# A change to a kernel

A Trainium2 kernel in Tile. Each change is traced through the code before it is run; then its result is given, and at the end why.

## The inputs

From the reference program:

~~~python
kernel_name = 'mk_adj_resnorm_d2_adj_1024_1dfe27'
def setup_inputs(seed: int = 0):
    np.random.seed(seed)
    _w = jnp.asarray
    def _rec_inputs():
        import jax
        import jax.numpy as jnp
        _gk = jax.random.key(seed)
        x = 7.22e-05 + 1 * jax.random.normal(jax.random.fold_in(_gk, 1), (2708, 1024), jnp.float32)
        _a = jax.random.bernoulli(jax.random.fold_in(_gk, 2), 0.00295421, (2708, 2708))
        _a = jnp.logical_or(_a, jnp.swapaxes(_a, -1, -2))
        _a = jnp.logical_or(_a, jnp.eye(2708, dtype=bool))
        adj = _a.astype(jnp.int32)
        return x, adj
    x, adj = _rec_inputs()
    def _L0_gnn_setup():
        import jax, jax.numpy as jnp
        import numpy as np
        N, D, O = (8192, 1024, 1024)
        key = jax.random.key(seed)
        ks = jax.random.split(key, 6)
        s = 1.0 / np.sqrt(D)
        x = jax.random.normal(ks[0], (N, D), dtype=jnp.float32)
        adj = jax.random.randint(ks[1], (N, N), 0, 2, dtype=jnp.int32)
        Wf = jax.random.normal(ks[2], (D, D), dtype=jnp.float32) * s
        Wg = jax.random.normal(ks[3], (D, D), dtype=jnp.float32) * s
        W = jax.random.normal(ks[4], (D, O), dtype=jnp.float32) * s
        bf = jnp.zeros((D,), dtype=jnp.float32)
        bg = jnp.zeros((D,), dtype=jnp.float32)
        bW = jnp.zeros((O,), dtype=jnp.float32)
        return {'x': x, 'adj': adj, 'Wf': Wf, 'bf': bf, 'Wg': Wg, 'bg': bg, 'W': W, 'bW': bW}
    _L0_gnn_all = _L0_gnn_setup()
    _L0_gnn_in = {k: v for k, v in _L0_gnn_all.items() if k in ('Wf', 'bf', 'Wg', 'bg', 'W', 'bW', )}
    del _L0_gnn_all
    def _L1_gnn_setup():
        import jax, jax.numpy as jnp
        import numpy as np
        N = 8192
        F_IN = 1024
        F_OUT = 1024
        ALPHA = 0.2
        NEG_INF = -9000000000000000.0
        key = jax.random.key(seed)
        k0, k1, k2, k3, k4 = jax.random.split(key, 5)
        input = jax.random.normal(k0, (N, F_IN), dtype=jnp.float32)
        W = jax.random.normal(k1, (F_IN, F_OUT), dtype=jnp.float32) * np.sqrt(2.0 / (F_IN + F_OUT)).astype(np.float32)
        a1 = jax.random.normal(k2, (F_OUT, 1), dtype=jnp.float32) * 0.05
        a2 = jax.random.normal(k3, (F_OUT, 1), dtype=jnp.float32) * 0.05
        adj = jax.random.randint(k4, (N, N), 0, 2, dtype=jnp.int32)
        return {'input': input, 'adj': adj, 'W': W, 'a1': a1, 'a2': a2}
    _L1_gnn_all = _L1_gnn_setup()
    _L1_gnn_in = {k: v for k, v in _L1_gnn_all.items() if k in ('W', 'a1', 'a2', )}
    del _L1_gnn_all
    return {
        "x": x,
        "adj": adj,
        "L0_gnn_Wf": _L0_gnn_in["Wf"],
        "L0_gnn_bf": _L0_gnn_in["bf"],
        "L0_gnn_Wg": _L0_gnn_in["Wg"],
        "L0_gnn_bg": _L0_gnn_in["bg"],
        "L0_gnn_W": _L0_gnn_in["W"],
        "L0_gnn_bW": _L0_gnn_in["bW"],
        "L1_gnn_W": _L1_gnn_in["W"],
        "L1_gnn_a1": _L1_gnn_in["a1"],
        "L1_gnn_a2": _L1_gnn_in["a2"],
    }
~~~

## The kernel

This version passes the check below. Parts that the changes do not touch are left out, as marked.

~~~python
from contextlib import ExitStack
import concourse.bass as bass
import concourse.tile as tile
from concourse import mybir
from concourse.masks import make_identity
from concourse._compat import with_exitstack
F32 = mybir.dt.float32
BF16 = mybir.dt.bfloat16
I32 = mybir.dt.int32
AF = mybir.ActivationFunctionType
ALU = mybir.AluOpType
AX = mybir.AxisListType
# ... lines 13 to 43 left out
class InOrder:
    def __init__(self, tc, engine):
        self.tc, self.engine, self.last = tc, engine, None
    def __getattr__(self, name):
        op = getattr(self.engine, name)
        def run(*args, **kwargs):
            made = self.tc.keep_in_program_order(op(*args, **kwargs))
            if self.last is not None:
# ... lines 52 to 80 left out
def listed_path(ctx, tc, x, adj, Wf, bf, Wg, bg, W, bW, W1, a1, a2, out):
    nc = tc.nc
    P = 128
    N, D = x.shape
    KC = D // P
    H = D // 512
    TW = D + 4
    NB = (N + P - 1) // P
    nsize = [min(P, N - P * b) for b in range(NB)]
    NG = (N + 31) // 32
    nrows = [32] + [P] * (NB - 1)
# ... lines 92 to 95 left out
    Q = 4
    assert len(TILES) == NG == 4 * NB - 3 and max(TILES) <= QT
    R0, R1 = 20, 33
    covers = lambda r: next(g for g in range(1, NG + 1, 4) if sum(TILES[:g]) >= r)
    NSL0 = covers(R1)
    pe, dve, act, pool, sp = (InOrder(tc, e) for e in (nc.tensor, nc.vector, nc.scalar, nc.gpsimd, nc.sync))
    const = ctx.enter_context(tc.tile_pool(name="const", bufs=1))
    small = ctx.enter_context(tc.tile_pool(name="small", bufs=3))
    dram = ctx.enter_context(tc.tile_pool(name="dram", bufs=1, space=bass.MemoryType.DRAM))
    ps_t = ctx.enter_context(tc.tile_pool(name="ps_t", bufs=2, space=bass.MemoryType.PSUM))
    ps_m = ctx.enter_context(tc.tile_pool(name="ps_m", bufs=2, space=bass.MemoryType.PSUM))
    ps_s = ctx.enter_context(tc.tile_pool(name="ps_s", bufs=1, space=bass.MemoryType.PSUM))
# ... lines 108 to 110 left out
    ident = const.tile([P, P], F32, name="ident")
    make_identity(nc, ident)
# ... lines 113 to 117 left out
    rep = const.tile([P, Q, 32], F32, name="rep")
    quad = const.tile([P, Q], F32, name="quad")
    nc.gpsimd.memset(quad, 0.0)
    for q in range(Q):
        rows = slice(32 * q, 32 * q + 32)
        nc.gpsimd.tensor_copy(stack[rows], ident[rows, rows])
        nc.gpsimd.memset(quad[rows, q:q + 1], 1.0)
    for q in range(Q):
        nc.gpsimd.tensor_copy(rep[:, q, :], stack)
    rep = rep.rearrange("p q i -> p (q i)")
# ... lines 128 to 142 left out
    def gather(engine, dst, table, idx, rows=N):
        return engine.indirect_dma_start(
            out=dst, out_offset=None, in_=table,
            in_offset=bass.IndirectOffsetOnAxis(ap=idx, axis=0), bounds_check=rows - 1, oob_is_err=False)
    wm = ctx.enter_context(tc.tile_pool(name="wm", bufs=1))
    M = wm.tile([P, KC, D], F32, name="M")
    rb = wm.tile([P, D], F32, name="rb")
    u1b = wm.tile([P, D], F32, name="u1b")
    u2b = wm.tile([P, D], F32, name="u2b")
    NSEG, SEG = 20, 136
    NCL = QT + 1
    with tc.tile_pool(name="pre", bufs=1) as pre:
# ... lines 155 to 191 left out
        def fill_highs():
# ... lines 193 to 195 left out
            for n, a, b in BLOCKS:
                for k, (g0, g1) in ((0, a), (2, b)):
# ... lines 198 to 200 left out
                    else:
                        for i, g in enumerate((g0, g1)):
                            nc.gpsimd.memset(h[:, at:at + 1, k + i:k + i + 1], float(g))
                at += n
        with tc.tile_pool(name="adjp", bufs=3) as adjp, tc.tile_pool(name="cands", bufs=2) as cands, \
                tc.tile_pool(name="wt", bufs=1) as wt, tc.tile_pool(name="stage", bufs=3) as stage:
            def row_parts(rest, dst):
                for i in range(3):
                    t = pre.tile([1, 512], BF16, name="part", bufs=2)
                    nc.gpsimd.tensor_copy(t, rest)
                    nc.gpsimd.dma_start(dst[i:i + 1], t)
# ... lines 212 to 222 left out
            def load_weights(upto):
                while len(loaded) < min(upto, len(order)):
                    w, k = order[len(loaded)]
                    t = stage.tile([P, D], F32, name="rows")
                    act.dma_start(t, w[k * P:(k + 1) * P, :])
                    loaded.append(t)
            at = iter(range(len(order)))
            def turned(dst):
                n = next(at)
                load_weights(n + 3)
                t = loaded[n]
                for k0 in range(0, KC, 4):
                    pt = ps_t.tile([P, 4, P], F32, name="pt")
                    for i in range(4):
                        pe.transpose(pt[:, i, :], t[:, (k0 + i) * P:(k0 + i + 1) * P], ident)
                    act.copy(dst[:, k0:k0 + 4, :], pt)
            def weights():
# ... lines 240 to 243 left out
                def m_product(k, h):
                    pm = ps_m.tile([P, H, 512], F32, name="pm")
# ... lines 246 to 248 left out
                    late.append(lambda: act.copy(M[:, k, h * 512:(h + 1) * 512], pm[:, 0, :]))
                def c_product(h):
                    half = slice(h * 512, (h + 1) * 512)
                    pm = ps_m.tile([P, H, 512], F32, name="pm")
# ... lines 253 to 257 left out
                    def take():
                        crow = pre.tile([1, 512], F32, name="rest", bufs=3)
                        act.copy(crow, pm[0:1, 0, :])
                        act.copy(rb[64:128, half], pm[64:128, 0, :])
                        for q in range(2):
                            act.copy(rb[32 * q:32 * q + 32, half], pm[64 + 32 * q:96 + 32 * q, 0, :])
                        row_parts(crow, c3[:, half])
                    late.append(take)
                def u_product(h, wT):
                    half = slice(h * 512, (h + 1) * 512)
                    pm = ps_m.tile([P, H, 512], F32, name="pm")
# ... lines 269 to 272 left out
                    def take():
                        for j, u in enumerate((u1b, u2b)):
                            mine, other = 64 * j, 64 - 64 * j
                            act.copy(u[mine:mine + 64, half], pm[mine:mine + 64, 0, :])
                            for q in (0, 32):
                                act.copy(u[other + q:other + q + 32, half], pm[mine + q:mine + q + 32, 0, :])
                    late.append(take)
                four = pre.tile([32, P], F32, name="four")
                for i, v in enumerate((bg, bf, a1, a2)):
# ... lines 282 to 287 left out
                pt = ps_t.tile([P, 4, P], F32, name="pt")
                pe.transpose(pt[:, 0, :32], four, ident[:32, :32])
                act.copy(cols.rearrange("p v k -> p (v k)"), pt[:, 0, :32])
                yield
                WgT[1] = half_tile()
                for k in range(KC):
# ... lines 294 to 298 left out
                    if k in (2, 5):
                        half = slice(k // 3 * 512, k // 3 * 512 + 512)
# ... lines 301 to 303 left out
                    yield
# ... lines 305 to 309 left out
                pt = ps_t.tile([P, 4, P], F32, name="pt")
                pe.matmul(pt[:, 0, 0:1], ones.to_broadcast([P, P]), t1, start=True, stop=True)
                act.copy(s0, pt[:, 0, 0:1])
                yield
                W1T = None
                for k in range(KC):
# ... lines 316 to 320 left out
                    yield
                flush()
                c_product(1)
                yield
# ... lines 325 to 329 left out
                yield
                flush()
                u_product(1, W1T)
                yield
                flush()
            def lists(b):
# ... lines 336 to 340 left out
                for cut in ([slice(0, 10 * SEG), slice(10 * SEG, N)] if b == 0 else [slice(0, N)]):
# ... lines 342 to 357 left out
            def keep_lists(b):
                n = nsize[b]
                act.activation(PL[:n, b], L[:n, b].rearrange("p (t q) -> p q t", q=Q), AF.Relu,
                                     scale=-1.0, bias=none[:n])
                act.dma_start(LD.rearrange("(n q) t -> n (q t)", q=Q)[b * P:b * P + n, :],
                                    PL[:n, b].rearrange("p q t -> p (q t)"))
            steps = weights()
            for b in range(NB):
# ... lines 366 to 370 left out
                if b > 0:
                    next(steps, None)
            for b in range(NB - 3, NB):
                keep_lists(b)
            for _ in steps:
# ... lines 376 to 385 left out
        pt = ps_t.tile([P, 4, P], F32, name="pt")
        pe.matmul(pt[:, 0, :NCL], lower, sumb[:, 0, :], start=True, stop=False)
        pe.matmul(pt[:, 0, :NCL], onesb, sumb[:, 1, :], start=False, stop=True)
        same = pre.tile([P, NB, NB], F32, name="same")
        nc.vector.tensor_tensor(same, bc(cls, 2, [P, NB, NB]), bc(cls, 1, [P, NB, NB]), op=ALU.is_equal)
# ... lines 391 to 405 left out
        act.activation(low4[:, :, 0, :], low, AF.Copy, scale=part4)
# ... lines 407 to 412 left out
        pt = ps_t.tile([P, 4, P], F32, name="pt")
# ... lines 414 to 419 left out
        pt = ps_t.tile([P, 4, P], F32, name="pt")
        pe.matmul(pt[:, 0, :NG], rep[:64], at64, start=True, stop=True)
        nc.vector.tensor_scalar(ids[:32, 0:1], pt[:32, 0, 0:1], 0.25, None, op0=ALU.mult)
        nc.vector.tensor_scalar(idq, pt[:, 0, :NG], qcol, None, op0=ALU.add)
        for q in range(Q):
            rows = slice(32 * q, 32 * q + 32)
            nc.vector.tensor_scalar(ids[rows, 1:], pt[rows, 0, 1:NG].rearrange("p (b g) -> p g b", g=Q)[:, q, :],
# ... lines 427 to 434 left out
    def turn(rows, n, dst, halves=False):
        pts = []
        for k0 in range(0, KC, 4):
            pt = ps_t.tile([P, 4, P], F32, name="pt")
            at = slice(64, 64 + n) if halves and k0 and n < P else slice(0, n)
            for k in range(4):
                pe.transpose(pt[:, k, :n], rows[at, (k0 + k) * P:(k0 + k + 1) * P], ident[at, at])
            pts.append(pt)
        yield
        for k0, pt in zip(range(0, KC, 4), pts):
            if halves and k0 and n == P:
                for a, b in ((0, 64), (64, 0)):
                    act.copy(dst[:, k0:k0 + 4, a:a + 64], pt[:, :, b:b + 64])
            else:
                act.copy(dst[:, k0:k0 + 4, :n], pt[:, :, :n])
    def product(n, xT, w, row=None):
        pm = ps_m.tile([P, H, 512], F32, name="pm")
        for h in range(H):
            half_product(pm, h, n, xT, w, row)
        return pm
    def half_product(pm, h, n, xT, w, row=None):
        c = slice(h * 512, (h + 1) * 512)
        if row is not None:
            pe.matmul(pm[:n, h, :], ones3[row:row + 3, :n], rows3[row:row + 3, c], start=True, stop=False)
        for k in range(KC):
            pe.matmul(pm[:n, h, :], xT[:, k, :n], w[:, k, c],
                      start=(row is None and k == 0), stop=(k == KC - 1))
    def two_products(n, xT, w, row=None):
        halves = [ps_m.tile([P, H, 512], F32, name="pm") for h in range(H)]
        for h in range(H):
            half_product(halves[h], h, n, xT, w, row)
        return halves
    def split_product(xT, w, parts, row=None, pm=None):
        pm = ps_m.tile([P, H, 512], F32, name="pm") if pm is None else pm
        for h in range(H):
            c = slice(h * 512, (h + 1) * 512)
            if row is not None:
                pe.matmul(pm[:32, h, :], ones3[row:row + 3, :32], rows3[row:row + 3, c], start=True, stop=False)
            for k in range(KC // Q):
                for p in range(Q):
                    i = p * KC // Q + k
                    pe.matmul(pm[32 * p:32 * p + 32, h, :], xT[:, i, :32], w[:, i, c],
                              start=(k == 0 and (row is None or p > 0)), stop=(k + 1 == KC // Q))
        yield
        act.copy(parts, flat(pm))
        yield
        pm = ps_m.tile([P, H, 512], F32, name="pm")
        for h in range(H):
            pe.matmul(pm[:, h, :], rep, parts[:, h * 512:(h + 1) * 512], start=True, stop=True)
        return pm
    def whole(steps):
        while True:
            try:
                next(steps)
# ... lines 489 to 495 left out
    def norm(z, n, made=None):
        st = small.tile([P, H, 6], F32, name="bst")
        mv = small.tile([P, 2], F32, name="mv")
        for h in range(H):
            if made is not None:
                made(h)
            dve.bn_stats(st[:n, h, :], z[:n, h * 512:(h + 1) * 512])
        dve.bn_aggr(mv[:n], st[:n])
        var, r, t = (small.tile([P, 1], F32, name=s) for s in ("var", "rstd", "newton"))
        dve.tensor_scalar(var[:n], mv[:n, 1:2], EPS, None, op0=ALU.add)
        ri, ti = r.bitcast(I32), t.bitcast(I32)
        dve.tensor_scalar(ti[:n], var.bitcast(I32)[:n], 1, None, op0=ALU.logical_shift_right)
        dve.tensor_scalar(ri[:n], ti[:n], -1.0, float(0x5F3759DF), op0=ALU.mult, op1=ALU.add)
        for _ in range(3):
# ... lines 510 to 512 left out
        sh = small.tile([P, 1], F32, name="sh")
        dve.tensor_scalar(sh[:n], mv[:n, 0:1], r[:n], -1.0, op0=ALU.mult, op1=ALU.mult)
        yield
        act.activation(z[:n, :D], z[:n, :D], AF.Identity, bias=sh[:n], scale=r[:n])
    MOST = max(sum(TILES[g] for g in gs) for gs in groups)
    HALF = max(sum(TILES[g] for g in gs[k:k + 2]) for gs in groups for k in (0, 2))
    class Unit:
        pass
    def cut(most, turns, order):
        units, at = [], 0
        for i, b in enumerate(order):
            u = Unit()
            u.b, u.gs, u.at = b, groups[b], at
            u.G, u.T, u.n = len(u.gs), max(TILES[g] for g in u.gs), nrows[b]
            u.tiles = [(k, g, t) for k, g in enumerate(u.gs) for t in range(TILES[g])]
            u.col = {(k, t): m for m, (k, g, t) in enumerate(u.tiles)}
            u.tiles.sort(key=lambda m: (m[0] // turns, m[2]))
            u.sc = scores[i % 2][:, :u.G, :u.T]
            assert len(u.tiles) <= min(most, MOST)
            at += len(u.tiles)
            units.append(u)
        return units
    class Layer:
        def __init__(self, units, rings, width, table, stp, flight=None):
            self.flight, self.issued = flight, []
            self.units, self.table, self.width, self.stp = units, table, width, stp
            self.first = {g: i for i, g in enumerate(g for u in units for g in u.gs)}
            self.slots = [(t, i) for t in rings for i in range(t.shape[1])]
            self.count = len(self.slots)
            self.order = [(u, g, t) for u in units for _, g, t in u.tiles]
            assert all(self.first[g] < NSL0 for _, g, _ in self.order[:self.count])
            self.next, self.free, self.most = 0, set(), len(self.order)
        def rows(self, m):
            t, k = self.slots[m % self.count]
            return t[:, k, :self.width]
        def gathers(self):
            while self.next < min(self.most, len(self.order)) and (self.next < self.count or self.next - self.count in self.free):
                u, g, t = self.order[self.next]
                idx = SL[:, g, t:t + 1] if self.next >= self.count else SL0[:, self.first[g], t:t + 1]
                made = gather(pool, self.rows(self.next), self.table, idx)
                if self.flight is not None:
# ... lines 554 to 558 left out
                    self.issued.append(made.ins.name)
                self.next += 1
        def soft(self, u):
            sc, shape = u.sc, [P, u.G, u.T]
            mq = small.tile([P, Q], F32, name="mq")
            dve.tensor_reduce(mq[:, :u.G], sc, AX.X, ALU.max)
            m4 = small.tile([32, Q, Q], F32, name="m4")
            for q in range(Q):
                dve.tensor_copy(m4[:, :u.G, q], mq[32 * q:32 * q + 32, :u.G])
            m1 = small.tile([32, Q], F32, name="m1")
            dve.tensor_reduce(m1[:, :u.G], m4[:, :u.G, :], AX.X, ALU.max)
            for q in range(Q):
                dve.tensor_copy(mq[32 * q:32 * q + 32, :u.G], m1[:, :u.G])
            dve.tensor_tensor(sc, sc, mq[:, :u.G].unsqueeze(2).to_broadcast(shape), op=ALU.subtract)
            act.activation(sc, sc, AF.Exp)
            u.st = self.stp.tile([P, MOST, 32], F32, name="st")
            k = 0
            while k < u.G:
                n, t = 1, TILES[u.gs[k]]
                while k + n < u.G and TILES[u.gs[k + n]] == t:
                    n += 1
                c, some = u.col[k, 0], [P, n, t, 32]
                dve.tensor_tensor(u.st[:, c:c + n * t, :].rearrange("p (g t) i -> p g t i", g=n),
# ... lines 582 to 584 left out
            u.rs = small.tile([P, Q], F32, name="rs")
            dve.tensor_reduce(u.rs[:, :u.G], sc, AX.X, ALU.add)
        def sums(self, u, po, hooks, y):
            pt = ps_t.tile([P, 4, P], F32, name="pt")
            place = lambda k, h: 32 * ((k + 2 * h) % 4)
            for h in range(H):
                for k in range(u.G):
                    j = place(k, h)
                    pe.matmul(pt[j:j + 32, 0, h:h + 1], stack, u.rs[:, k:k + 1], start=True, stop=True)
            ri = small.tile([P, H], F32, name="ri")
            spans = [(slice(0, P), slice(0, H))] if u.G == 4 else \
                [(slice(j, j + 32), slice(h, h + 1)) for h in range(H) for j in (place(0, h),)]
            for rows, h in spans:
                dve.reciprocal(ri[rows, h], pt[rows, 0, h])
            index = {(k, t): m for m, (k, g, t) in enumerate(u.tiles)}
            queues = []
            for c in range(4):
                two = [(k, h) for h, k in enumerate((c, (c + 2) % 4)) if k < u.G]
                queues.append([(k, h, t) for t in range(u.T) for k, h in two if t < TILES[u.gs[k]]])
            done, halves = 0, {}
            while any(queues):
                now = [q.pop(0) for q in queues if q]
                for k, h, t in now:
                    j = place(k, h)
                    pe.matmul(po[j:j + 32, h, :], u.st[:, u.col[k, t], :],
                              self.rows(u.at + index[k, t])[:, h * 512:(h + 1) * 512],
                              start=(t == 0), stop=(t == TILES[u.gs[k]] - 1))
                for k, h, t in now:
                    halves[k, t] = halves.get((k, t), 0) + 1
                    if halves[k, t] == H:
                        self.free.add(u.at + index[k, t])
                        self.gathers()
                        for f in hooks.get(done, []):
                            f()
                        done += 1
            for k, fs in sorted(hooks.items()):
                if k >= done:
                    for f in fs:
                        f()
            for h in range(H):
                rows = slice(0, P) if u.G == 4 else slice(place(0, h), place(0, h) + 32)
                c = slice(h * 512, (h + 1) * 512)
                act.activation(y[rows, c], po[rows, h, :], AF.Copy, scale=ri[rows, h:h + 1])
    def masked(u, ks=None):
        k, n = (0, u.G) if ks is None else (ks[0], len(ks))
# ... lines 630 to 636 stand in the diff
            sc, shape = u.sc[:, k0:k0 + n, :], [P, n, u.T]
            def across(src, op):
                r4 = small.tile([32, Q, Q], F32, name="r4")
                for q in range(Q):
                    dve.tensor_copy(r4[:, :n, q], src[32 * q:32 * q + 32, :n])
                r1 = small.tile([32, Q], F32, name="r1")
                dve.tensor_reduce(r1[:, :n], r4[:, :n, :], AX.X, op)
                return r1
            mq = small.tile([P, Q], F32, name="mq")
            dve.tensor_reduce(mq[:, :n], sc, AX.X, ALU.max)
            m1 = across(mq, ALU.max)
            for q in range(Q):
                dve.tensor_copy(mq[32 * q:32 * q + 32, :n], m1[:, :n])
            dve.tensor_tensor(sc, sc, mq[:, :n].unsqueeze(2).to_broadcast(shape), op=ALU.subtract)
            act.activation(sc, sc, AF.Exp)
            u.st[k0] = self.stp.tile([P, HALF, 32], F32, name="st")
            at = 0
            for k in ks:
                t = TILES[u.gs[k]]
                some = [P, t, 32]
                dve.tensor_tensor(u.st[k0][:, at:at + t, :], sc[:, k - k0, :t].unsqueeze(2).to_broadcast(some),
                                  stack.unsqueeze(1).to_broadcast(some), op=ALU.mult)
                at += t
            rs = small.tile([P, Q], F32, name="rs")
# ... lines 661 to 671 stand in the diff
                col[k] = at
                at += TILES[u.gs[k]]
            index = {(k, t): m for m, (k, g, t) in enumerate(u.tiles)}
            for t in range(max(TILES[u.gs[k]] for k in ks)):
                for k in ks:
                    n = TILES[u.gs[k]]
# ... lines 678 to 692 stand in the diff
    def spread(v, n, name):
        qd = small.tile([P, Q], F32, name=name)
        dve.tensor_scalar(qd[:n], quad[:n], v, None, op0=ALU.mult)
        return qd
    ring = ctx.enter_context(tc.tile_pool(name="ring", bufs=1)).tile([P, R0, TW], F32, name="ring")
    with ExitStack() as s0s:
        new_pool = lambda name, bufs: s0s.enter_context(tc.tile_pool(name=name, bufs=bufs))
        Wt = new_pool("w0", 1).tile([P, KC, D], F32, name="Wt")
        tp, frp = new_pool("tp", 2), new_pool("frp", Q)
        stp, xp, yp, jp = (new_pool(n, 1) for n in ("stp0", "xp", "yp", "jp0"))
        zs = new_pool("zp", 1).tile([P, TW], F32, name="z")
        seq = [1, 0, *range(2, NB)]
        units = cut(R0, 2, seq)
        lay = Layer(units, [ring], D, x, stp)
        xb, q, qd, F, Fr, xTs, yTs, Wp, y, Z = ({} for _ in range(10))
        def load_x(b):
            xb[b] = xp.tile([P, D], F32, name="xb") if b > 0 else zs[:, :D]
            gather(pool, xb[b][:nrows[b]], x, ids[:nrows[b], b:b + 1])
        def dot(a, v, n, col):
            j = jp.tile([P, D], BF16, name="j")
            dve.scalar_tensor_tensor(j[:n], a, 1.0, v[:n], op0=ALU.mult, op1=ALU.mult, accum_out=col)
        def q_dot(b):
            n = nrows[b]
            qs = small.tile([P, 1], F32, name="qs")
            dot(xb[b][:n], rb, n, qs[:n])
            qd[b] = spread(qs[:n], n, "qd")
        def q_spread(b):
            n = nrows[b]
            pt = ps_t.tile([P, 4, P], F32, name="pt")
            pe.matmul(pt[:, 0, :Q], rep[:n], qd.pop(b)[:n], start=True, stop=True)
            yield
            q[b] = small.tile([P, Q], F32, name="q")
            dve.tensor_scalar(q[b], pt[:, 0, :Q], s0, None, op0=ALU.add)
        def x_turn(b):
            xTs[b] = tp.tile([P, KC, P], F32, name="xT")
            for _ in turn(xb[b], nrows[b], xTs[b]):
                pass
        def f_product(b):
            F[b] = product(nrows[b], xTs.pop(b), M, 0)
        def replicate(b, k):
            Fr[b, k] = frp.tile([P, D], F32, name="Fr")
            for p in range(Q):
                act.copy(Fr[b, k][32 * p:32 * p + 32, :], flat(F[b])[32 * k:32 * k + 32, :])
        def dots(u, lo, hi):
            for m in range(lo, hi):
                k, g, t = u.tiles[m]
                dot(lay.rows(u.at + m), Fr[u.b, k], P, u.sc[:, k, t:t + 1])
        def soft(u):
            dve.tensor_tensor(u.sc, u.sc, q[u.b][:, :u.G].unsqueeze(2).to_broadcast([P, u.G, u.T]), op=ALU.add)
            dve.scalar_tensor_tensor(u.sc, u.sc, 0.0, masked(u), op0=ALU.max, op1=ALU.add)
            lay.soft(u)
        def load_residual(b):
            t, at = lay.slots[(lay.next + b + 2 - NB) % lay.count]
            Z[b] = zs if b + 2 < NB else t[:, at, :]
            gather(pool, Z[b][:nrows[b], :D], x, ids[:nrows[b], b:b + 1])
        def close(b):
            n, m, z = nrows[b], valid[b], Z.pop(b)
            pm = Wp.pop(b)
            def add(h):
                c = slice(h * 512, (h + 1) * 512)
# ... lines 753 to 755 left out
            steps = norm(z, n, None if b + 1 < NB else add)
            next(steps)
            yield
            for _ in steps:
                pass
            sp.dma_start(X1S[start[b]:start[b] + m, :], z[:m, :D])
            yield
            dot(z[:n, :D], u2b, n, z[:n, D:D + 1])
            dot(z[:n, :D], u1b, n, f1[:n, b:b + 1])
            yield
            if z is not zs:
                pool.memset(z[:, D + 1:], 0.0)
            scatter(T1[:, :], ids[:m, b:b + 1], z[:m])
        def first_gathers(g0, g1):
            at = lay.first[g0]
            dve.tensor_scalar(SL0[:, at:at + g1 - g0], SL[:, g0:g1, :], float(N - 1), None, op0=ALU.min)
            lay.gathers()
# ... lines 773 to 778 left out
        lay.most = len(units[0].tiles) // 2
# ... lines 780 to 782 left out
        next(spread1)
        load_x(2)
        lay.most = len(units[0].tiles)
        lay.gathers()
        load_lists(2)
        lay.most += len(units[1].tiles)
        first_gathers(0, 1)
        x_turn(0)
        halves = two_products(P, xTs.pop(1), M, 0)
        pool.memset(zs[:, D:], 0.0)
        load_lists(3)
        next(spread0)
        for steps in (spread1, spread0):
            for _ in steps:
                pass
        xTs[2] = tp.tile([P, KC, P], F32, name="xT")
        turn2 = turn(xb[2], nrows[2], xTs[2])
        next(turn2)
        small_f = split_product(xTs.pop(0), M, yp.tile([P, D], F32, name="y"), 0,
                                ps_s.tile([P, H, 512], F32, name="po"))
        next(small_f)
        for k in range(Q):
            Fr[1, k] = frp.tile([P, D], F32, name="Fr")
        for ks in ((0, 1), (2, 3)):
            for h in range(H):
                c = slice(h * 512, (h + 1) * 512)
                for k in ks:
                    for p in range(Q):
                        act.copy(Fr[1, k][32 * p:32 * p + 32, c], halves[h][32 * k:32 * k + 32, h, :])
            for _ in turn2:
                pass
        next(small_f)
# ... lines 815 to 819 left out
        next(spread2)
        Fr[0, 0] = zs[:, :D]
        act.copy(Fr[0, 0], flat(whole(small_f)))
        act.dma_start(Wt, W.rearrange("(k p) d -> p k d", p=P))
        dots(units[0], 0, len(units[0].tiles))
        lay.most = len(lay.order)
        for g in range(5, max(g for _, g, _ in lay.order[:lay.count]) + 1, 4):
            first_gathers(g, g + 4)
        soft(units[0])
        for _ in spread2:
            pass
        closing, loaded = iter(()), 3
        for k, u in enumerate(units):
# ... lines 833 to 837 left out
            po = ps_s.tile([P, H, 512], F32, name="po")
            y[b] = yp.tile([P, D], F32, name="y")
            if back is not None:
                for _ in yTs[back][1]:
                    pass
            reps = list(range(len(nxt.gs))) if nxt is not None and not first else []
            for r in reps[:1]:
                replicate(nxt.b, r)
            next(closing, None)
            if loaded is not None:
                q_dot(loaded)
                loaded = None
            next(closing, None)
            for r in reps[1:3]:
                replicate(nxt.b, r)
            if nxt is None:
                for _ in closing:
                    pass
                Wp[back] = product(P, yTs.pop(back)[0], Wt, 32)
            lay.sums(u, po, {12: [lambda s=closing: [None for _ in s]]}, y[b])
            closing = iter(())
            if ahead is not None and not first:
# ... lines 860 to 863 left out
            if back is not None and nxt is not None:
# ... lines 865 to 871 left out
            spreading = iter(())
            if ahead is not None and not first:
                spreading = q_spread(ahead)
                next(spreading)
            for r in reps[3:]:
                replicate(nxt.b, r)
            if ahead is not None and not first:
                f_product(ahead)
            if ahead == NB - 1:
                sp.dma_start(M, W1.rearrange("(k p) d -> p k d", p=P))
            yT = tp.tile([P, KC, P], F32, name="xT")
            steps = turn(y[b], nrows[b], yT, halves=True)
            next(steps)
            yTs[b] = yT, steps
            if k + 2 == NB:
                for _ in steps:
                    pass
            if k + 4 < NB and not first:
                load_lists(seq[k + 4])
            if nxt is not None:
                dots(nxt, 0, len(nxt.tiles))
            for _ in spreading:
                pass
            if nxt is not None:
                soft(nxt)
            if back is not None:
                closing = close(back)
                next(closing)
        b = NB - 1
        load_residual(b)
        for _ in yTs[b][1]:
            pass
        Wp[b] = two_products(P, yTs.pop(b)[0], Wt, 32)
        for _ in closing:
            pass
        for _ in close(b):
# ... lines 908 to 914 stand in the diff
        order1 = sorted(range(NB), key=lambda b: (sum(TILES[g] for g in groups[b]), b))
        units = cut(R1, 2, order1)
        for u in units:
            u.st, u.ri = {}, {}
        lay = Halves(units, [ring, more], TW, T1[:, :], stp, 5)
        done1 = {b: i for i, b in enumerate(order1)}
        for u in units:
# ... lines 922 to 933 stand in the diff
            for k in ks:
                at = [lay.slots[(u.at + m) % lay.count] for m, tile in enumerate(u.tiles) if tile[0] == k]
                t0 = 0
                while t0 < len(at):
                    t, s = at[t0]
                    step = at[t0 + 1][1] - s if t0 + 1 < len(at) and at[t0 + 1][0] is t else 0
                    c = 1
                    while step > 0 and t0 + c < len(at) and at[t0 + c][0] is t and at[t0 + c][1] == s + c * step:
                        c += 1
                    dve.tensor_scalar(u.sc[:, k, t0:t0 + c], t[:, s:s + (c - 1) * step + 1:max(step, 1), D],
                                      f1q[:, u.b, k:k + 1], None, op0=ALU.add)
                    t0 += c
            sc = u.sc[:, ks[0]:ks[0] + len(ks), :]
            dve.scalar_tensor_tensor(sc, sc, SLOPE, sc, op0=ALU.mult, op1=ALU.max)
            dve.tensor_add(sc, sc, off)
            lay.soft(u, ks)
        def close1(b, pm):
            m, z = valid[b], x1[done1[b] % 3]
            sp.dma_start(z[:m], X1S[start[b]:start[b] + m, :])
            last = b == order1[-1]
            def add(h):
                c = slice(h * 512, (h + 1) * 512)
                dve.scalar_tensor_tensor(z[:m, c], pm[h][:m, h, :], 0.0, z[:m, c], op0=ALU.max, op1=ALU.add)
            if not last:
                dve.scalar_tensor_tensor(z[:m], flat(pm)[:m], 0.0, z[:m], op0=ALU.max, op1=ALU.add)
            for _ in norm(z, m, add if last else None):
                pass
            yield
            scatter(out, ids[:m, b:b + 1], z[:m])
        over = ovp.tile([P, NG, QT], F32, name="over")
        def mark_over(b):
            for g in groups[b]:
                if g == 0:
                    for q in range(Q):
                        pool.memset(over[32 * q:32 * q + valid[0], 0, TILES[0]:], 1.0)
                elif TILES[g] < QT:
                    pool.memset(over[:, g, TILES[g]:], 1.0)
        def count_over():
            dve.scalar_tensor_tensor(over, SL, float(N), over, op0=ALU.is_lt, op1=ALU.mult)
            dve.tensor_reduce(bad[:, 0:1], over, AX.XY, ALU.add)
            dve.tensor_reduce(bad[:, 0:1], bad, AX.X, ALU.add)
            pt = ps_t.tile([P, 4, P], F32, name="pt")
            pe.matmul(pt[0:1, 0, 0:1], bad[:, 0:1], ones, start=True, stop=True)
            act.copy(flag, pt[0:1, 0, 0:1])
        parts = [(u, ks) for u in units for ks in (((0, 1), (2, 3)) if u.G == Q else ((0,),))]
# ... lines 979 to 994 stand in the diff
            closing = iter(())
# ... lines 996 to 1018 stand in the diff
                        mark_over(i)
                if k == NB // 2 + 1:
                    count_over()
                if k + 2 == NB:
                    unfit = nc.values_load(flag[0:1, 0:1])
            if made is not None:
                closing = close1(*made)
# ... lines 1026 to 1039 stand in the diff
            pass
    return unfit
@with_exitstack
def general_path(
    ctx: ExitStack,
    tc: tile.TileContext,
    x: bass.AP,
    adj: bass.AP,
    Wf: bass.AP,
    bf: bass.AP,
    Wg: bass.AP,
    bg: bass.AP,
    W: bass.AP,
    bW: bass.AP,
    W1: bass.AP,
    a1: bass.AP,
    a2: bass.AP,
    out: bass.AP,
):
    nc = tc.nc
    P = 128
    N, D = x.shape
    KC = D // P
    H = D // 512
    size = split_nodes(N)
    NB = len(size)
    off = [sum(size[:i]) for i in range(NB)]
    groups = []
    for i in range(NB):
        if groups and len(groups[-1]) < 4 and size[groups[-1][0]] >= size[i] and (
                size[groups[-1][0]] == size[i] or i == NB - 1):
            groups[-1].append(i)
        else:
            groups.append([i])
# ... lines 1074 to 1076 left out
    const = ctx.enter_context(tc.tile_pool(name="const", bufs=1))
    small = ctx.enter_context(tc.tile_pool(name="small", bufs=2))
    dram = ctx.enter_context(tc.tile_pool(name="dram", bufs=1, space=bass.MemoryType.DRAM))
    ps_m = ctx.enter_context(tc.tile_pool(name="ps_m", bufs=2, space=bass.MemoryType.PSUM))
    ps_t = ctx.enter_context(tc.tile_pool(name="ps_t", bufs=2, space=bass.MemoryType.PSUM))
    ps_o = ctx.enter_context(tc.tile_pool(name="ps_o", bufs=2, space=bass.MemoryType.PSUM))
# ... lines 1083 to 1086 left out
    G = const.tile([P, KC * N], F32, name="G")
    gT = G.rearrange("p (k n) -> p k n", k=KC)
    ident = const.tile([P, P], F32, name="ident")
    make_identity(nc, ident)
# ... lines 1091 to 1096 left out
    turn = [0]
    def evac(dst, src):
        turn[0] += 1
        if turn[0] % 2:
            nc.vector.tensor_copy(dst, src)
        else:
            nc.scalar.copy(dst, src)
    def transpose_rows(rows, n, dst):
        for k0 in range(0, KC, 4):
            pt = ps_t.tile([P, 4, P], F32, name="pt")
            for k in range(4):
                nc.tensor.transpose(pt[:, k, :n], rows[:n, (k0 + k) * P:(k0 + k + 1) * P], ident[:n, :n])
            evac(dst[:, k0:k0 + 4, :n], pt[:, :, :n])
    with tc.tile_pool(name="wring", bufs=8) as wring, tc.tile_pool(name="bwp", bufs=1) as bwp:
        wf = G[:, 0:KC * D].rearrange("p (k d) -> p k d", k=KC)
# ... lines 1112 to 1114 left out
        def load_x(i):
            xs = G[:, xs0 + (i % NXS) * D:xs0 + (i % NXS + 1) * D]
            nc.sync.dma_start(xs[:size[i]], x[off[i]:off[i] + size[i], :])
            return xs
        def x_group(g):
            rows = [load_x(i) for i in groups[g]]
            for i, r in zip(groups[g], rows):
                transpose_rows(r, size[i], VT[:, i])
        def f_group(g):
            ib, w = groups[g], size[groups[g][0]]
            nb = len(ib)
            st = G[:, stage0 + (g % 2) * 4 * D:stage0 + (g % 2 + 1) * 4 * D].rearrange(
                "p (b k n) -> p b k n", b=4, k=KC)
            for o in range(KC):
                pm = ps_m.tile([P, 512], F32, name="pm")
# ... lines 1130 to 1133 left out
                nc.scalar.activation(st[:, :nb, o, :w], pm[:, :nb * w].rearrange("p (b n) -> p b n", b=nb),
                                     AF.Identity, bias=bft[:, o:o + 1])
            for b, i in enumerate(ib):
                nc.gpsimd.dma_start(
                    fts[i * P:(i + 1) * P, :].rearrange("p (k n) -> p k n", k=KC)[:, :, :size[i]],
                    st[:, b, :, :size[i]])
# ... lines 1140 to 1154 left out
        for o in range(KC):
            t = wring.tile([P, KC, P], F32, tag="w", name="wg")
            nc.sync.dma_start(t, Wg[:, o * P:(o + 1) * P].rearrange("(k p) d -> p k d", p=P))
            wg.append(t)
        ww = []
        for o in range(KC):
# ... lines 1161 to 1163 left out
                pm = ps_m.tile([P, 512], F32, name="pm")
# ... lines 1165 to 1171 left out
            ww.append(t)
        for i in range(NB):
            n = size[i]
            po = ps_o.tile([P, H, 512], F32, name="po")
            for h in range(H):
                nc.tensor.matmul(po[:n, h, :], ident[:H, h:h + 1].to_broadcast([H, n]), bw2,
                                 start=True, stop=False)
                for k in range(KC):
                    nc.tensor.matmul(po[:n, h, :], VT[:, i, k, :n], ww[k][:, h * 512:(h + 1) * 512],
                                     start=False, stop=(k == KC - 1))
            for h in range(H):
                evac(V[:n, i, h * 512:(h + 1) * 512], po[:n, h, :])
    att = ctx.enter_context(tc.tile_pool(name="att", bufs=2))
# ... lines 1185 to 1196 left out
    def soft(i):
        n = size[i]
        NM[i] = small.tile([P, 1], F32, name="nm")
        RS[i] = small.tile([P, 1], F32, name="rs")
        nc.vector.tensor_reduce(NM[i][:n], S[i][:n], AX.X, ALU.max, negate=True)
        nc.scalar.activation(S[i][:n], S[i][:n], AF.Exp, bias=NM[i][:n], accum_out=RS[i][:n])
    def attend(i, hooks):
        n = size[i]
        po = ps_o.tile([P, H, 512], F32, name="po")
        def turn_group(q):
            pt = ps_t.tile([P, 4, P], F32, name="pt")
            for b, j in enumerate(groups[q]):
                nc.tensor.transpose(pt[:size[j], b, :n], S[i][:n, off[j]:off[j] + size[j]], ident[:n, :n])
            st = att.tile([P, 4, P], F32, name="sT")
            jn = [size[j] for j in groups[q]]
            if len(set(jn)) == 1:
                evac(st[:jn[0], :len(jn), :n], pt[:jn[0], :len(jn), :n])
            else:
                for b, m in enumerate(jn):
                    evac(st[:m, b, :n], pt[:m, b, :n])
            return st
        st = turn_group(0)
        for q in range(NG):
            nxt = turn_group(q + 1) if q + 1 < NG else None
            for b, j in enumerate(groups[q]):
                for h in range(H):
                    nc.tensor.matmul(po[:n, h, :], st[:size[j], b, :n], V[:size[j], j, h * 512:(h + 1) * 512],
# ... lines 1224 to 1226 left out
            st = nxt
        return po
    def finish(i, po, xt, zt, res, dst, relu):
        n = size[i]
        rows = slice(off[i], off[i] + n)
        nc.sync.dma_start(xt[:n], res[rows, :])
        ri = small.tile([P, 1], F32, name="ri")
        nc.vector.reciprocal(ri[:n], RS[i][:n])
        st = small.tile([P, H, 6], F32, name="bst")
        mv = small.tile([P, 2], F32, name="mv")
        for h in range(H):
            c = slice(h * 512, (h + 1) * 512)
            if relu:
                nc.scalar.activation(zt[:n, c], po[:n, h, :], AF.Relu, scale=ri[:n])
                nc.vector.tensor_add(zt[:n, c], zt[:n, c], xt[:n, c])
            else:
                nc.vector.scalar_tensor_tensor(zt[:n, c], po[:n, h, :], ri[:n], xt[:n, c],
                                               op0=ALU.mult, op1=ALU.add)
            nc.vector.bn_stats(st[:n, h, :], zt[:n, c])
        nc.vector.bn_aggr(mv[:n], st[:n])
        sd = small.tile([P, 1], F32, name="sd")
# ... lines 1248 to 1250 left out
        nc.gpsimd.dma_start(dst[rows, :], zt[:n])
# ... lines 1252 to 1258 left out
            pm = ps_m.tile([P, 512], F32, name="pm")
# ... lines 1260 to 1264 left out
    w1 = G[:, 0:KC * D].rearrange("p (k d) -> p k d", k=KC)
    at = KC * D
    f2b = G[:, at:at + N]
    at += N
    rot = [G[:, at + b * D:at + (b + 1) * D] for b in range(4)]
    at += 4 * D
    a1b, a2b = (G[:, at + b * D:at + (b + 1) * D] for b in range(2))
    at += 2 * D
    xT1 = [G[:, at + b * D:at + (b + 1) * D].rearrange("p (k n) -> p k n", k=KC) for b in range(2)]
    at += 2 * D
    junk = G[:, at:at + D]
# ... lines 1276 to 1278 left out
    for i in range(NB):
# ... lines 1280 to 1288 left out
        po = attend(i, hooks)
        finish(i, po, S[i][:, D:2 * D], S[i][:, 0:D], x, x1s, False)
# ... lines 1291 to 1295 left out
    for i in range(NB):
# ... lines 1297 to 1299 left out
        po = ps_o.tile([P, H, 512], F32, name="po")
        for h in range(H):
            for k in range(KC):
                nc.tensor.matmul(po[:n, h, :], xT1[i % 2][:, k, :n], w1[:, k, h * 512:(h + 1) * 512],
                                 start=(k == 0), stop=(k == KC - 1))
        for h in range(H):
            evac(V[:n, i, h * 512:(h + 1) * 512], po[:n, h, :])
# ... lines 1307 to 1309 left out
        pt = ps_t.tile([P, 4, P], F32, name="pt")
        nc.tensor.transpose(pt[:, 0, :n], f2[:n, i:i + 1].to_broadcast([n, P]), ident[:n, :n])
# ... lines 1312 to 1324 left out
    for i in range(NB):
        hooks = {}
        if i + 1 < NB:
            for g in range(NG):
                hooks.setdefault(g // 2, []).append(lambda g=g: score1(i + 1, g))
            hooks.setdefault((NG + 1) // 2, []).append(lambda: soft(i + 1))
        po = attend(i, hooks)
        finish(i, po, rot[i % 2], rot[2 + i % 2], x1s, out, True)
# ... lines 1333 to 1335 left out
def kernel(**inputs):
# ... lines 1337 to 1343 left out
    for name in _INS:
        a = _np.ascontiguousarray(inputs[name])
        arrays[f"in_{name}_dram"] = a
        args.append(nc.dram_tensor(f"in_{name}_dram", a.shape, _mybir.dt.from_np(a.dtype), kind="ExternalInput").ap())
    for i, (shape, dtype) in enumerate(_OUTS):
        dt = _mybir.dt.from_np(_np.dtype(dtype))
        args.append(nc.dram_tensor(f"out_{i}_dram", shape, dt, kind="ExternalOutput").ap())
# ... lines 1351 to 1355 left out
~~~

## The check

Each version is built for the chip and then run in the instruction-level simulator with its race detector on. The run must end, and the outputs must be finite and agree with the reference within bounds. A version can fail by a data race, a semaphore race, a deadlock, NaN or inf, wrong values, a read of memory that it has not written, or a refusal by the build. The simulator fills memory that was never written with NaN and refuses most reads of bytes that still belong to an earlier tile. Tile gives a tile its slot at its first write; tiles of one tag take their slots in the order in which the code first writes them, while other ready work may be reordered; a deadlock over slots is found when the kernel is built.

## Change 1, to the kernel above

~~~diff
--- before.py
+++ after.py
@@ -630,7 +630,7 @@
         o = small.tile([P, Q, QT], F32, name="off")[:, :n, :u.T]
         dve.tensor_scalar(o, SL[:, u.gs[k]:u.gs[k] + n, :u.T], float(N), -1e30, op0=ALU.is_ge, op1=ALU.mult)
         return o
-    place = lambda k, h: 32 * ((k + 2 * h) % 4)
+    place = lambda k, h: 32 * (k % 2 + 2 * h)
     class Halves(Layer):
         def soft(self, u, ks):
             k0, n = ks[0], len(ks)
@@ -661,11 +661,11 @@
             dve.tensor_reduce(rs[:, :n], sc, AX.X, ALU.add)
             r1 = across(rs, ALU.add)
             dve.reciprocal(r1[:, :n], r1[:, :n])
-            u.ri[k0] = small.tile([P, H], F32, name="ri")
+            u.ri[k0] = small.tile([P, 1], F32, name="ri")
             for h in range(H):
                 for k in ks:
                     j = place(k, h)
-                    dve.tensor_copy(u.ri[k0][j:j + 32, h:h + 1], r1[:, k - k0:k - k0 + 1])
+                    dve.tensor_copy(u.ri[k0][j:j + 32], r1[:, k - k0:k - k0 + 1])
         def sums(self, u, po, ks):
             st, at, col = u.st[ks[0]], 0, {}
             for k in ks:
@@ -678,15 +678,24 @@
                     if t < n:
                         for h in range(H):
                             j = place(k, h)
-                            pe.matmul(po[j:j + 32, h, :], st[:, col[k] + t, :],
+                            pe.matmul(po[j:j + 32], st[:, col[k] + t, :],
                                       self.rows(u.at + index[k, t])[:, h * 512:(h + 1) * 512],
                                       start=(t == 0), stop=(t == n - 1))
             self.free.update(u.at + m for (k, t), m in index.items() if k in ks)
+        def spans(self, ks):
+            return [slice(0, P)] if len(ks) == 2 else [slice(place(ks[0], h), place(ks[0], h) + 32) for h in range(H)]
         def out(self, u, po, ks, y):
+            for rows in self.spans(ks):
+                act.activation(y[rows], po[rows], AF.Copy, scale=u.ri[ks[0]][rows])
+        def turn(self, y, ks, dst):
+            pt = ps_t.tile([P, 4, P], F32, name="pt")
+            for rows in self.spans(ks):
+                for c in range(4):
+                    pe.transpose(pt[:, c, rows], y[rows, c * P:(c + 1) * P], ident[rows, rows])
+            yield
+            n = 32 * len(ks)
             for h in range(H):
-                j = place(ks[0], h)
-                rows, c = slice(j, j + 32 * len(ks)), slice(h * 512, (h + 1) * 512)
-                act.activation(y[rows, c], po[rows, h, :], AF.Copy, scale=u.ri[ks[0]][rows, h:h + 1])
+                act.copy(dst[:, 4 * h:4 * h + 4, 32 * ks[0]:32 * ks[0] + n], pt[:, :, 64 * h:64 * h + n])
     def load_lists(b):
         for g in groups[b]:
             gather(pool, SL[:, g, :], LD[:, :], idq[:, g:g + 1], N * Q)
@@ -908,7 +917,8 @@
             pass
     with ExitStack() as s1s:
         new_pool = lambda name, bufs: s1s.enter_context(tc.tile_pool(name=name, bufs=bufs))
-        tp, yp, ovp = (new_pool(n, 1) for n in ("tp1", "yp1", "ovp"))
+        tp, yp = (new_pool(n, 2) for n in ("tp1", "yp1"))
+        ovp = new_pool("ovp", 1)
         stp = new_pool("stp1", 3)
         x1 = [rb, u1b, u2b]
         more = new_pool("ring1", 1).tile([P, R1 - R0, TW], F32, name="more")
@@ -922,12 +932,12 @@
             g, at = u.gs[0], lay.first[u.gs[0]]
             if u.at < lay.count:
                 dve.tensor_scalar(SL0[:, at:at + u.G], SL[:, g:g + u.G, :], float(N - 1), None, op0=ALU.min)
-        fq = ovp.tile([P, NB, Q], F32, name="fq")
+        fq = u2b[:, :NB * Q].rearrange("p (b q) -> p b q", b=NB)
         f1q = ovp.tile([P, NB, Q], F32, name="f1q")
         dve.tensor_tensor(fq, f1.unsqueeze(2).to_broadcast([P, NB, Q]), quad.unsqueeze(1).to_broadcast([P, NB, Q]),
                           op=ALU.mult)
         pt = ps_t.tile([P, 4, P], F32, name="pt")
-        pe.matmul(pt[:, 0, :Q * NB], rep, fq.rearrange("p b q -> p (b q)"), start=True, stop=True)
+        pe.matmul(pt[:, 0, :Q * NB], rep, u2b[:, :NB * Q], start=True, stop=True)
         dve.tensor_copy(f1q.rearrange("p b q -> p (b q)"), pt[:, 0, :Q * NB])
         def scores1(u, ks):
             off = masked(u, ks)
@@ -979,16 +989,23 @@
         lay.gathers()
         pool.memset(over, 0.0)
         scores1(*parts[0])
-        closing, pieces, whole_y = iter(()), [], None
-        def piece(b, yT, h, pm):
+        closing, pieces, turning = iter(()), [], None
+        banks = ps_s.tile([P, H, 512], F32, name="po")
+        yT = {}
+        def piece(b, h, pm):
             if h == 0:
                 pm.append(ps_m.tile([P, H, 512], F32, name="pm"))
-            half_product(pm[0], h, nrows[b], yT, M)
+            half_product(pm[0], h, nrows[b], yT[b], M)
             return (b, pm[0]) if h + 1 == H else None
-        for n, (u, ks) in enumerate(parts):
+        def turn_half(u, ks, y):
             b = u.b
             if ks[0] == 0:
-                po = ps_s.tile([P, H, 512], F32, name="po")
+                yT[b] = tp.tile([P, KC, P], F32, name="yT")
+            steps = lay.turn(y, ks, yT[b])
+            next(steps)
+            return steps
+        for n, (u, ks) in enumerate(parts):
+            b, po = u.b, banks[:, n % 2, :]
             lay.sums(u, po, ks)
             for _ in closing:
                 pass
@@ -996,23 +1013,20 @@
             lay.gathers()
             made = pieces.pop(0)() if pieces else None
             steps = iter(())
-            if whole_y is not None:
-                c, yc = whole_y
-                yT = tp.tile([P, KC, P], F32, name="yT")
-                steps = turn(yc, nrows[c], yT, halves=True)
-                next(steps)
-                pm = []
-                pieces += [lambda c=c, yT=yT, h=h, pm=pm: piece(c, yT, h, pm) for h in range(H)]
-                whole_y = None
+            if turning is not None:
+                v, kv, _ = turning
+                steps = turn_half(*turning)
+                if kv[-1] + 1 == v.G:
+                    pm = []
+                    pieces += [lambda c=v.b, h=h, pm=pm: piece(c, h, pm) for h in range(H)]
             if n + 1 < len(parts):
                 scores1(*parts[n + 1])
-            if ks[0] == 0:
-                y = yp.tile([P, D], F32, name="y1")
+            y = yp.tile([P, 512], F32, name="y1")
             lay.out(u, po, ks, y)
             for _ in steps:
                 pass
+            turning = u, ks, y
             if ks[-1] + 1 == u.G:
-                whole_y = b, y
                 k = done1[b]
                 for i in (2 * k, 2 * k + 1):
                     if i < NB:
@@ -1026,14 +1040,13 @@
                 next(closing)
         while pieces:
             made = pieces.pop(0)()
-        yT = tp.tile([P, KC, P], F32, name="yT")
-        for _ in turn(y, nrows[b], yT, halves=True):
+        for _ in turn_half(*turning):
             pass
         for _ in closing:
             pass
         closing = close1(*made)
         next(closing)
-        prod = two_products(P, yT, M)
+        prod = two_products(P, yT[b], M)
         for _ in closing:
             pass
         for _ in close1(b, prod):
~~~

### Trace

1. The hunks in order.
- `place` becomes `32 * (k % 2 + 2 * h)`: partition offsets for `Halves`.
- `u.ri[k0]` shrinks to `[P, 1]`.
- The matmul target becomes a 2-D `po`. New `spans`, a new `out`, and a new `Halves.turn` (tag `pt`).
- `tp1` and `yp1` go to 2 bufs.
- `fq` becomes a view of `u2b`, which is also `x1[2]`.
- One `banks` tile `[P, 2, 512]` from `ps_s`. `yT` becomes a dict, and `turn_half` is new.
- Loop: `y1` is `[P, 512]` per part, with `turning` in place of `whole_y`.
- Tail: `turn_half(*turning)` and `yT[b]`.

2. Placement. N = 2708, NB = 22, NG = 85, H = 2. That gives 21 units with G = 4, one unit with G = 1 and 43 parts. `Layer.sums` binds its own local `place`, so layer 0 is untouched. For ks = (0,1): (k0,h0)→0, (k1,h0)→32, (k0,h1)→64, (k1,h1)→96. The pair (2,3) maps the same way. For ks = (0,): offsets 0 and 64. All starts are legal multiples of 32.

3. PSUM accumulation. Do four open groups in one bank clear each other's bits? The Trainium skill's page "PSUM — Partial Sum Buffer" says a first matmul clears bits only over the bank × the quadrants it writes, and that groups in different quadrants are independent. Each group writes `po[j:j + 32]` with a distinct j, and `start=(t == 0)` holds per group. The stationary `st[:, .., :]` spans 128 partitions, so these are column tiles of one row tile. Each output is 512 fp32, one bank.

4. Reuse of `banks`. Part 0 uses bank 0, part 1 bank 1, part 2 bank 0, and part 42 bank 0. Part n+2's matmuls overwrite what `lay.out` of part n reads. Both are accesses to one tile, traced in that order, so Tile puts a write-after-read wait between them. PSUM total: `pt` 2×1, `pm` 2×2, `po` 2 = 8 banks, unchanged. The layer-0 `po` tile has its last reader before layer 1 starts, so the single slot frees.

5. `ri` and `out`. With two groups, the copies fill partitions 0–127 and `out` reads `slice(0, P)`. With one group, rows 0:32 and 64:96 are written in `ri`, `po` and `y`, and `spans` yields exactly those two slices. `ri` has 3 bufs: `scores1(*parts[n + 1])` writes the next one before `out` of part n reads the current one, so two are live.

6. `turn`, two groups. `y[p, f]` holds node 32·ks[0] + p%64, column (p//64)·512 + f. The transpose of `y[:, c*128:(c+1)*128]` gives `pt[f', c, p]`. For h, `pt[:, :, 64h:64h+64]` goes to `dst[:, 4h:4h+4, 32*ks[0]:+64]`: chunk 4h+c covers columns 512h + 128c + f', and the node offset is 0 or 64. The two parts together fill all 8×128 columns of `yT[b]`. The old code also put group k at node column 32k after its `halves` swap, so the node order agrees.

7. `turn`, one group: coverage. The transposes write `pt[:, c, 0:32]` and `pt[:, c, 64:96]`. The copies read `pt[:, :, 0:32]` and `pt[:, :, 64:96]`, with n = 32. `half_product` reads `xT[:, k, :32]` because `nrows[0]` = 32. Every byte read has a writer.

8. `turn`, one group: which PE tiles share the bank? `pt` is `[P, 4, P]` fp32, 2048 bytes, one bank. The loop issues four transposes with operands `y[0:32, ..]`, `ident[0:32, 0:32]`, followed directly by four with `y[64:96, ..]`, `ident[64:96, 64:96]`.
- The Trainium skill's page "TensorE: Matmul & The Clock Gate" takes the row position from the operands' start partition, so these are row tiles 0 and 64. It also says different row groups run concurrently.
- Both sets write partitions 0–127 of the same bank, so every quadrant is shared.
- "PSUM — Partial Sum Buffer" states that different row tiles cannot access one bank at the same time, and that software must synchronise them. A collision was measured from 4 columns up, and these writes are 32 columns wide.

9. Does anything order the two sets? The fourth and fifth transposes are neighbours on `pe`. Their bytes are disjoint (columns 0:32 against 64:96), but they share one bank. Tile gives two TensorE instructions queue order only, which does not suffice across these two row tiles within one PSUM tile. Matmuls complete in program order, but they still overlap in time.
- The body of `InOrder` is partly left out. The printed part shows `keep_in_program_order` and no completion wait.
- The passing `turn` kept the row tiles apart. It takes a new `pt` per `k0`, and `at = slice(64, 64 + n) if halves and k0 and n < P` puts row tile 64 in the second tile, so in another bank. The change removes that separation.
- The G = 1 unit is always turned, in the loop on the part after it. The conflict stands on every schedule.

10. Slots of `yT` and `y1`.
- `y1` of part n is written late in trip n and read by transposes in trip n+1, before part n+1's is written. Two bufs suffice.
- For unit A with parts n and n+1: `yT[A]` is written in trips n+1 and n+2, and its pieces run in trips n+3 and n+4.
- `yT[B]` is first written in n+3. `yT[C]` is first written in n+5, after A's last piece.
- With the single-part unit S at part 0: `yT[S]` is written in trip 1 and read in trips 2 and 3. The next unit's tile is written from trip 2, and the third unit's from trip 4, by which time S is free.
- A mid-sequence S delays the queue by one trip. The pop precedes the turn within a trip, and the copy waits on PE work issued earlier, so no cycle forms.

11. Tail. At loop end the previous unit has one piece left, so `made` is set. The last `turning` has ks = (2,3), so no new tile is allocated and `yT[b]` is completed before `two_products(P, yT[b], M)` reads it.

12. `fq` in `u2b`. The DVE write of 88 columns follows the last layer-0 `dot(.., u2b, ..)`. The matmul reads exactly those columns. The later DMA into `x1[2]` in `close1` is a tracked write after that read, and `z[:m]` is overwritten in full.

13. SBUF. `yT` grows by 4096 bytes per partition, `y1` stays at 4096 (2×2048), and `fq` frees 352, for +3744. The total cannot be formed, since tiles of several pools are left out.

14. Weighing. Indexing, written bytes, accumulation flags and slots close in steps 2–7 and 10–12. Space is open but shows no overflow. The fault that remains is in steps 8–9: transposes from row tiles 0 and 64 write one PSUM bank back to back with no wait. The forecast is a PSUM bank conflict, reported as a data race.

Verdict before the run: it fails with a data race (chance of passing: 27 in 100).

### Result

The version failed with a data race.

~~~text
PsumBankConflict: PSUM bank conflict (core 0): PE WRITE(pt_8998) and the earlier PE WRITE(pt_8998) both use PSUM bank 1, partitions 0-31, and nothing orders them: the earlier instruction is PE instruction #2700 and engine PE is only synchronized with PE instructions through #2680. PSUM collision: two Tensor Engine matmuls from different row tiles (stationary operands at SBUF partitions 0 and 64, tiling mode 32x128) write the same PSUM bank quadrant (partitions 0-127 and 0-127) without ordering. The PE array runs different row tiles of one tiling mode concurrently; on trn2 this is NRT error 1004 (PSUM_COLLISION) at 4 or more fp32 columns per matmul and silently wrong sums at 1-2 columns.
Prior Instruction I-9002 :  PE Matmult out=[dt.float32@pt_8998_set+384:[[512, 128], [1, 32]]] in=[dt.float32@ident_75_set:[[128, 32], [1, 32]], dt.float32@y1_8946_set+384:[[512, 32], [1, 128]]] start_tensor_calc=True stop_tensor_calc=True is_transpose=True tile_size=(32, 128) tile_position=(0, 0) 
Current Instruction I-9003 :  PE Matmult out=[dt.float32@pt_8998_set+64:[[512, 128], [1, 32]]] in=[dt.float32@ident_75_set+8256:[[128, 32], [1, 32]], dt.float32@y1_8946_set+32768:[[512, 32], [1, 128]]] start_tensor_calc=True stop_tensor_calc=True is_transpose=True tile_size=(32, 128) tile_position=(64, 0) 
~~~

## Trying a fix

Steps 8 and 9 found this fault. In pt_8998, I-9002 is the last transpose of slice 0:32 (c = 3, offset 384, row tile 0); I-9003 is the first of slice 64:96 (c = 0, offset 64, row tile 64). Each span needs its own `pt` tile.

~~~diff
--- before.py
+++ after.py
@@ -689,12 +689,15 @@
                 act.activation(y[rows], po[rows], AF.Copy, scale=u.ri[ks[0]][rows])
         def turn(self, y, ks, dst):
-            pt = ps_t.tile([P, 4, P], F32, name="pt")
+            pts = []
             for rows in self.spans(ks):
+                pt = ps_t.tile([P, 4, P], F32, name="pt")
                 for c in range(4):
                     pe.transpose(pt[:, c, rows], y[rows, c * P:(c + 1) * P], ident[rows, rows])
+                pts.append(pt)
             yield
             n = 32 * len(ks)
             for h in range(H):
-                act.copy(dst[:, 4 * h:4 * h + 4, 32 * ks[0]:32 * ks[0] + n], pt[:, :, 64 * h:64 * h + n])
+                act.copy(dst[:, 4 * h:4 * h + 4, 32 * ks[0]:32 * ks[0] + n],
+                         pts[h % len(pts)][:, :, 64 * h:64 * h + n])
     def load_lists(b):
         for g in groups[b]:
~~~

Row tiles 0 and 64 now write two live `pt` tiles, hence two banks. Each copy reads the tile and columns its span wrote; a pair of groups still uses one tile. `ps_t` has 2 slots, both are emptied in the same trip, and no other `pt` is first written between, so no slot deadlock is expected. PSUM stays at 8 banks. Code after the first single-group turn remains unproven, but its slots and indices check out. Chance of passing: 87 in 100.

The patched version passed the check.

The run confirms that the refused pair no longer shares a bank and that no second fault was hidden behind it; the patched version was not run on a chip. The patch cures the fault: it puts the two row tiles in two banks, without a wait between them, and the check is untouched. It gives up only a spare `ps_t` slot while the one-group unit turns; pairs of groups still use one tile. The printed code shows no other place to mend.

## Why change 1 failed

The rule comes from the message and from the Trainium skill's page "PSUM — Partial Sum Buffer": different row tiles may not access one bank at once, and software must keep them apart. That page reports error 1004 from 4 fp32 columns up; these writes are 32 wide, so a chip is exposed too (not run). Before the change, a fresh `pt` per `k0` in `turn` protected them.

The trace in hindsight. The trace's forecast was right, and steps 8 and 9 decided it. Step 10 counts right: "its pieces run in trips n+3 and n+4" holds for every four-group unit whose pieces run in the loop when the one-group unit is part 0, since that unit's pieces run in trips 2 and 3 and leave no backlog. With that unit in mid-sequence, every later piece runs a trip late, as step 10 says: parts n, n+1 give pieces in n+4 and n+5. Step 11's single leftover piece holds without that delay; with it two pieces are left, and `made` is still set. Step 9 rested partly on the left-out `InOrder` body; the message confirms no wait there. Step 10's "S at part 0" was an assumption, `TILES` being left out. Step 13's open space total is settled: the version built, and the patched version keeps those pools.

To carry over. When a change makes TensorE transposes or matmuls take operands from different row tiles (here 0 and 64), check whether their outputs share a PSUM tile, including in a rare short branch such as a one-group unit. For row tiles of one tiling mode that write one bank quadrant, disjoint columns do not separate them, and neither does queue order; give each row tile its own live PSUM tile, or have the later set wait until the earlier one has completed.
